# Attention pipeline on the tensor engine: the query and key projections of a later head are issued separately, around the score matmuls

A Trainium2 kernel in raw Bass, reviewed for correctness before it was run.

## The reference

~~~python
import numpy as np
import jax
import jax.numpy as jnp
def _softmax(x, axis=-1):
    return jax.nn.softmax(x, axis=axis)
def _gelu(x):
    return jax.nn.gelu(x, approximate=True)
def _silu(x):
    return jax.nn.silu(x)
def _sigmoid(x):
    return jax.nn.sigmoid(x)
def _layernorm(x, axis=-1, eps=1e-05):
    m = jnp.mean(x, axis=axis, keepdims=True)
    v = jnp.var(x, axis=axis, keepdims=True)
    return (x - m) / jnp.sqrt(v + eps)
def _scatter_add(tgt, idx, src, axis=0):
    return tgt.at[idx].add(src)
def _segment_sum(src, seg, n):
    return jax.ops.segment_sum(src, seg, n)
kernel_name = 'mk_seq_preln_d1_jaxref_r8_c5e590'
def setup_inputs(seed: int=0):
    np.random.seed(seed)
    _w = jnp.asarray
    def _L0_attn_setup():
        import jax, jax.numpy as jnp
        import numpy as np
        MIN_TIMESCALE = 1.0
        MAX_TIMESCALE = 10000.0
        def llama_rope(x):
            B, S, N, H = x.shape
            half = H // 2
            fraction = 2.0 * jnp.arange(0, half, dtype=jnp.float32) / H
            timescale = MIN_TIMESCALE * (MAX_TIMESCALE / MIN_TIMESCALE) ** fraction
            position = jnp.arange(S, dtype=jnp.float32)[None, :, None, None]
            sinusoid = position / timescale[None, None, None, :]
            sin, cos = (jnp.sin(sinusoid), jnp.cos(sinusoid))
            xr = x.astype(jnp.float32).reshape(B, S, N, half, 2)
            x1, x2 = (xr[..., 0], xr[..., 1])
            r1 = x1 * cos - x2 * sin
            r2 = x2 * cos + x1 * sin
            out = jnp.stack((r1, r2), axis=-1).reshape(B, S, N, H)
            return out.astype(x.dtype)
        key = jax.random.key(seed)
        kx, kq, kk, kv, ko = jax.random.split(key, 5)
        B, S, D, N, H = (4, 256, 256, 16, 128)
        x = jax.random.normal(kx, (B, S, D), dtype=jnp.float32)
        wq = jax.random.normal(kq, (D, N, H), dtype=jnp.float32) / np.sqrt(D)
        wk = jax.random.normal(kk, (D, N, H), dtype=jnp.float32) / np.sqrt(D)
        wv = jax.random.normal(kv, (D, N, H), dtype=jnp.float32) / np.sqrt(D)
        wo = jax.random.normal(ko, (N, H, D), dtype=jnp.float32) / np.sqrt(N * H)
        return {'x': x, 'wq': wq, 'wk': wk, 'wv': wv, 'wo': wo}
    _L0_attn_in = _L0_attn_setup()
    def _L0_ffn_setup():
        import jax, jax.numpy as jnp
        import numpy as np
        B, S, H = (2, 256, 256)
        E, I, K = (8, 176, 2)
        SHARED_I = 176 * 2
        def _moe_forward(hidden_states, gate_w, w1, w3, w2, sw1, sw3, sw2):
            x = hidden_states.reshape(-1, H)
            T = x.shape[0]
            logits = x @ gate_w.T
            scores = jax.nn.softmax(logits, axis=-1)
            topk_w, topk_idx = jax.lax.top_k(scores, K)
            topk_w = topk_w / jnp.sum(topk_w, axis=-1, keepdims=True)
            h = jnp.einsum('th,ehi->eti', x, w1)
            g = jnp.einsum('th,ehi->eti', x, w3)
            y_all = jnp.einsum('eti,eih->eth', jax.nn.silu(h) * g, w2)
            tok = jnp.arange(T)[:, None]
            y_sel = y_all[topk_idx, tok]
            y = jnp.sum(y_sel * topk_w[..., None], axis=1)
            shared = jax.nn.silu(x @ sw1) * (x @ sw3) @ sw2
            return (y + shared).reshape(hidden_states.shape)
        key = jax.random.key(seed)
        ks = jax.random.split(key, 8)
        s = 0.02
        return {'hidden_states': jax.random.normal(ks[0], (B, S, H), jnp.float32), 'gate_w': jax.random.normal(ks[1], (E, H), jnp.float32) * s, 'w1': jax.random.normal(ks[2], (E, H, I), jnp.float32) * s, 'w3': jax.random.normal(ks[3], (E, H, I), jnp.float32) * s, 'w2': jax.random.normal(ks[4], (E, I, H), jnp.float32) * s, 'sw1': jax.random.normal(ks[5], (H, SHARED_I), jnp.float32) * s, 'sw3': jax.random.normal(ks[6], (H, SHARED_I), jnp.float32) * s, 'sw2': jax.random.normal(ks[7], (SHARED_I, H), jnp.float32) * s}
    _L0_ffn_in = _L0_ffn_setup()
    _d = {'L0_attn_x': _L0_attn_in['x'], 'L0_attn_wq': _L0_attn_in['wq'], 'L0_attn_wk': _L0_attn_in['wk'], 'L0_attn_wv': _L0_attn_in['wv'], 'L0_attn_wo': _L0_attn_in['wo'], 'L0_ffn_gate_w': _L0_ffn_in['gate_w'], 'L0_ffn_w1': _L0_ffn_in['w1'], 'L0_ffn_w3': _L0_ffn_in['w3'], 'L0_ffn_w2': _L0_ffn_in['w2'], 'L0_ffn_sw1': _L0_ffn_in['sw1'], 'L0_ffn_sw3': _L0_ffn_in['sw3'], 'L0_ffn_sw2': _L0_ffn_in['sw2']}
    _x0 = _d['L0_attn_x']
    _d['L0_attn_x'] = jax.random.normal(jax.random.fold_in(jax.random.key(seed), 1), (8, 256, 256), dtype=_x0.dtype)
    del _x0
    return _d
def reference(L0_attn_x, L0_attn_wq, L0_attn_wk, L0_attn_wv, L0_attn_wo, L0_ffn_gate_w, L0_ffn_w1, L0_ffn_w3, L0_ffn_w2, L0_ffn_sw1, L0_ffn_sw3, L0_ffn_sw2):
    def _L0_attn_ref(x, wq, wk, wv, wo):
        import jax, jax.numpy as jnp
        import numpy as np
        MIN_TIMESCALE = 1.0
        MAX_TIMESCALE = 10000.0
        def llama_rope(x):
            B, S, N, H = x.shape
            half = H // 2
            fraction = 2.0 * jnp.arange(0, half, dtype=jnp.float32) / H
            timescale = MIN_TIMESCALE * (MAX_TIMESCALE / MIN_TIMESCALE) ** fraction
            position = jnp.arange(S, dtype=jnp.float32)[None, :, None, None]
            sinusoid = position / timescale[None, None, None, :]
            sin, cos = (jnp.sin(sinusoid), jnp.cos(sinusoid))
            xr = x.astype(jnp.float32).reshape(B, S, N, half, 2)
            x1, x2 = (xr[..., 0], xr[..., 1])
            r1 = x1 * cos - x2 * sin
            r2 = x2 * cos + x1 * sin
            out = jnp.stack((r1, r2), axis=-1).reshape(B, S, N, H)
            return out.astype(x.dtype)
        q = jnp.einsum('bsd,dnh->bsnh', x, wq)
        k = jnp.einsum('bsd,dnh->bsnh', x, wk)
        v = jnp.einsum('bsd,dnh->bsnh', x, wv)
        q = llama_rope(q)
        k = llama_rope(k)
        head_dim = q.shape[-1]
        q = q / jnp.sqrt(jnp.asarray(head_dim, q.dtype))
        S = q.shape[1]
        logits = jnp.einsum('bqnh,bknh->bnqk', q, k)
        causal = jnp.tril(jnp.ones((S, S), dtype=bool))
        logits = jnp.where(causal[None, None, :, :], logits, jnp.asarray(-1e+30, logits.dtype))
        probs = jax.nn.softmax(logits.astype(jnp.float32), axis=-1).astype(v.dtype)
        attn = jnp.einsum('bnqk,bknh->bqnh', probs, v)
        return jnp.einsum('bqnh,nhd->bqd', attn, wo)
    def _L0_ffn_ref(hidden_states, gate_w, w1, w3, w2, sw1, sw3, sw2):
        import jax, jax.numpy as jnp
        import numpy as np
        B, S, H = (2, 256, 256)
        E, I, K = (8, 176, 2)
        SHARED_I = 176 * 2
        def _moe_forward(hidden_states, gate_w, w1, w3, w2, sw1, sw3, sw2):
            x = hidden_states.reshape(-1, H)
            T = x.shape[0]
            logits = x @ gate_w.T
            scores = jax.nn.softmax(logits, axis=-1)
            topk_w, topk_idx = jax.lax.top_k(scores, K)
            topk_w = topk_w / jnp.sum(topk_w, axis=-1, keepdims=True)
            h = jnp.einsum('th,ehi->eti', x, w1)
            g = jnp.einsum('th,ehi->eti', x, w3)
            y_all = jnp.einsum('eti,eih->eth', jax.nn.silu(h) * g, w2)
            tok = jnp.arange(T)[:, None]
            y_sel = y_all[topk_idx, tok]
            y = jnp.sum(y_sel * topk_w[..., None], axis=1)
            shared = jax.nn.silu(x @ sw1) * (x @ sw3) @ sw2
            return (y + shared).reshape(hidden_states.shape)
        return _moe_forward(hidden_states, gate_w, w1, w3, w2, sw1, sw3, sw2)
    x = L0_attn_x
    x = x + _L0_attn_ref(_layernorm(x, axis=-1), L0_attn_wq, L0_attn_wk, L0_attn_wv, L0_attn_wo)
    x = x + _L0_ffn_ref(_layernorm(x, axis=-1), L0_ffn_gate_w, L0_ffn_w1, L0_ffn_w3, L0_ffn_w2, L0_ffn_sw1, L0_ffn_sw3, L0_ffn_sw2)
    return x
_drawn_inputs = setup_inputs
def setup_inputs(seed=0):
    import zlib
    import numpy as np
    out = dict(_drawn_inputs(seed))
    spreads = {}
    factors = {'L0_ffn_gate_w': 6.691,
     'L0_ffn_w1': 5.867,
     'L0_ffn_w3': 5.818,
     'L0_ffn_w2': 5.807,
     'L0_ffn_sw1': 2.949,
     'L0_ffn_sw3': 2.915,
     'L0_ffn_sw2': 2.91}
    for name, (base, spread) in spreads.items():
        noise = np.random.default_rng([zlib.crc32(name.encode()), seed]).standard_normal(out[name].shape)
        drawn = base * np.exp(spread * noise) if base else spread * noise
        out[name] = jnp.asarray(drawn.astype(out[name].dtype))
    for name, factor in factors.items():
        out[name] = (out[name] * factor).astype(out[name].dtype)
    return out
~~~

## The kernel before

This version passed the check below.

Parts that the change does not touch are left out, as marked.

~~~python
from contextlib import ExitStack
import itertools
import numpy as np
import concourse.bass as bass
from concourse import mybir
F32 = mybir.dt.float32
F32R = mybir.dt.float32r
I32 = mybir.dt.int32
ALU = mybir.AluOpType
ACT = mybir.ActivationFunctionType
AX = mybir.AxisListType
P = 128
B, S, D = 8, 256, 256
N, H = 16, 128
DC = D // P
ST = S // P
G, GH = 4, 4
GW = GH * H
NT = B * ST
E, I = 8, 176
SI = 2 * I
UW = 2 * I
EPS = 1e-5
MASKED = -1e30
SCALE = float(H) ** -0.5
BIG = 3.0e38
NSTAGE = 5
CH = 512
EARLY = 6 * DC
WHOLE = N
X_AFTER = [15, 17, 19, 21, 23, 25, 27]
GE = 3 * DC * GW
NU = E + 2
SB = 3
S_TAIL = SI - (SB - 1) * P
E_TAIL = I - P
TOP = 2
PAIRS = TOP * B * S
NJ = (PAIRS - E) // P + E
REGION = B * S + P
XROWS = E * REGION + E * P
S1 = 4
SEQS = 7
NF = (TOP * SEQS * S - E * (P - 1) + P - 1) // P
NL = NJ - NF
NM = max(NF, NL)
TURN, GATE, RANK = 3, 4, 9
BY_POOL = 12
XSLOTS = 4
ESLOTS, NEAR = 12, 4
YSLOTS = 8
RP = 8
RAW = 1
WARM, AGAIN = 25, 8
RW = D + 1
DCONST = E * E + 16 + 2 * NM + E
def build(nc, x, wq, wk, wv, wo, gate_w, w1, w3, w2, sw1, sw3, sw2, cos_t, sin_t, mask_t, ident_t,
          order_t, base_t, own_t, route_t, plan_t, zero_t, out):
    ctx = ExitStack()
    with ctx:
        def sb(name, shape, dt=F32):
            return ctx.enter_context(nc.sbuf_tensor(name, shape, dt))
        def sem(name):
            return ctx.enter_context(nc.semaphore(name))
# ... lines 65 to 119 left out
        US = 2 * DC * UW
        ups_s = [whl[0][:, b * US:(b + 1) * US].rearrange("p (u c m) -> p u c m", u=2, c=DC) for b in range(2)]
        d0 = 2 * US
        DE = 4 * D
        downs_e = whl[0][:, d0:d0 + E * DE].rearrange("p (e k m) -> p e k m", e=E, k=2)
        UE = 2 * DC * UW
# ... lines 126 to 164 left out
        xs_d = nc.dram_tensor("rows_by_expert", (XROWS, RW), F32, kind="Internal").ap()
        res_d = nc.dram_tensor("results_by_token", (PAIRS + E * (S + P), D), F32, kind="Internal").ap()
        w_d = nc.dram_tensor("weights_split", (2, P, G * GE), F32, kind="Internal").ap()
        xt_d = nc.dram_tensor("rows_transposed", (B, P, ST * D), F32, kind="Internal").ap()
        bank = [ctx.enter_context(nc.psum_tensor(f"bank{a}", [P, 512], F32)) for a in range(8)]
# ... lines 170 to 222 left out
        v_lo = sem("v_lo")
        qk_ps = sem("qk_ps")
        rope_mul = sem("rope_mul")
        rope_add = sem("rope_add")
# ... lines 227 to 344 left out
        NATT = len(pieces)
        kept_at = []
        def add_kept(loads, width, places):
            pair = len(kept_at) % 2
            parts = [stage[:, RAW + 2 * pair + b, :].bitcast(F32R)[:, 0:width] for b in range(2)]
            add_piece(loads, [(lambda t: t[:, 0:width], parts[0], parts[1])])
            kept_at.append([(stage[0:r, RAW + 2 * pair + b, at:at + n], w_d[a, q:q + r, to:to + n])
                            for b, at, n, r, a, q, to in places])
# ... lines 353 to 374 left out
        NP = len(pieces)
        def kept_count(k):
            return sum(16 * len(kept_at[m]) for m in range(k % 2, k + 1, 2))
        def slot_of(n):
            return n % NSTAGE if n < NATT else 0
        def user_before(n):
            return max((m for m in range(n) if slot_of(m) == slot_of(n)), default=None)
        staged_count, total = [], [0] * NSTAGE
        for n, (loads, _) in enumerate(pieces):
            total[slot_of(n)] += 16 * len(loads)
            staged_count.append(total[slot_of(n)])
        FIRST, LAST = 0, B - 1
        def split_schedule():
            heads = [(FIRST, h) for h in range(10) for _ in range(2)]
            heads += [(b, h) for b in range(1, LAST) for h in (0, 2, 4, 8, 10)]
            assert len(heads) == NP - EARLY
            plan = {}
            for n, where in enumerate(heads, EARLY):
                plan.setdefault(where, []).append(n)
            return plan
        plan = split_schedule()
        def split_now(b, h):
            return plan.get((b, h), [])
        def wait(eng, s, value):
            if not isinstance(value, int) or value > 0:
                eng.wait_ge(s, value)
        def rope_sum(eng, h):
            a = h % 2
            eng.tensor_tensor(roped[:, a], rope_cos[:, a], rope_sin[:, a], ALU.add).then_inc(rope_add, 1)
        block = ctx.enter_context(nc.Block())
        @block.sync
        def _(sp):
            x_t = x.rearrange("b (t p) d -> p (b t) d", p=P)
            sp.dma_start(resid[:, 0:ST, :], x_t[:, 0:ST, :]).then_inc(x_in, 16)
            sp.dma_start(ident[:, :], ident_t).then_inc(ident_in, 16)
            def rows_in(t):
                if t >= XSLOTS:
                    sp.wait_ge(xs_lo, t - XSLOTS + 1)
                sp.wait_ge(xt_stored, 16 * (t // ST + 1))
                src = xt_d[t // ST][:, t % ST * D:(t % ST + 1) * D].rearrange("p (c s) -> p c s", c=DC)
                sp.dma_start(xs_slot[t % XSLOTS], src).then_inc(xs_in[t % XSLOTS], 16)
            cleared_parts = []
            def clear(k, half):
                wait(sp, cleared, 16 * len(cleared_parts))
                rows, some = slice(k * S, min((k + 1) * S, REGION)), slice(half * E // 2, (half + 1) * E // 2)
                here = xs_d[0:E * REGION, :].rearrange("(e r) d -> e r d", e=E)[some, rows, :]
                zero = zero_t[0:E * S, :].rearrange("(e r) d -> e r d", e=E)[some]
                sp.dma_start(here, zero[:, 0:rows.stop - rows.start, :]).then_inc(cleared, 16)
                cleared_parts.append((k, half))
            def piece_in(n):
                m = user_before(n)
                if m is not None:
                    sp.wait_ge(w_lo[lo_by(m)], lo_count(m + 1, lo_by(m)))
                for view, src in pieces[n][0]:
                    sp.dma_start(view(stage[:, slot_of(n), :]), src).then_inc(staged[slot_of(n)], 16)
            for n in range(NATT):
                piece_in(n)
                if n == 2:
                    for dst, src in ((cosn, cos_t), (sinn, sin_t)):
                        sp.dma_start(dst[:, :], src).then_inc(tables_in, 16)
                if n == 5:
                    sp.dma_start(mask[:, :], mask_t).then_inc(mask_in, 16)
                if n == 13:
                    sp.dma_start(xt2[:, 0:2, :], order_t).then_inc(order_in, 16)
                    sp.dma_start(route[:, :], route_t).then_inc(route_in, 16)
                    sp.dma_start(base[:, :], base_t).then_inc(route_in, 16)
                    sp.dma_start(own[:, :], own_t).then_inc(own_in, 16)
                    with nc.allow_non_contiguous_dma(reason="the router's 2048 weights are transposed"):
                        for c in range(DC):
                            sp.dma_start(gate_t[:, c, :], gate_w[:, c * P:(c + 1) * P].rearrange("e p -> p e")).then_inc(
                                route_in, 16)
                if n in X_AFTER:
                    b = 1 + X_AFTER.index(n)
                    sp.dma_start(resid[:, b * ST:(b + 1) * ST, :], x_t[:, b * ST:(b + 1) * ST, :]).then_inc(
                        x1_in if b == 1 else x_rest_in, 16)
            for lo, hi, part in ((E_TAIL, 64, 2), (E_TAIL, P, 3), (64 + E_TAIL, P, 2)):
                there = w_d[0, lo:hi, d0:d0 + E * DE].rearrange("p (e m) -> p e m", e=E)[:, :, part * D:(part + 1) * D]
                sp.dma_start(there, zero_t[0:(hi - lo) * E, 0:D].rearrange("(p e) d -> p e d", e=E)).then_inc(blank, 16)
            def keep(k):
                sp.wait_ge(w_lo[1], lo_count(NATT + k + 1, 1))
                for part, there in kept_at[k]:
                    sp.dma_start(there, part).then_inc(kept[k % 2], 16)
            parts_left = [(k, half) for k in range(B + 1) for half in range(2)]
            NK = NP - NATT
            clear(*parts_left.pop(0))
            clear(*parts_left.pop(0))
            piece_in(NATT)
            for k in range(NK):
                if k + 1 < NK:
                    piece_in(NATT + k + 1)
                keep(k)
                if 1 <= k % 5 <= 3 and parts_left:
                    clear(*parts_left.pop(0))
            assert not parts_left
            sp.wait_ge(cleared, 16 * len(cleared_parts))
            sp.dma_start(xs_d[E * REGION:XROWS, :], zero_t[E * S:, :]).then_inc(cleared, 16)
            CLEARED = 16 * (len(cleared_parts) + 1)
            def free(g):
                sp.wait_ge(qk_ps, LAST * N + (g + 1) * GH)
                sp.wait_ge(v_ps, LAST * 2 * G + 2 * (g + 1))
            def part_in(a, lo, hi, done):
                sp.dma_start(whl[a][:, lo:hi].bitcast(F32), w_d[a, :, lo:hi]).then_inc(done, 16)
            sp.wait_ge(blank, 48)
            for a in range(2):
                sp.wait_ge(kept[a], kept_count(NK - 2 + (NK + a) % 2))
            def tile_in(j):
                if j == NEAR:
                    sp.wait_ge(y_ps, B * N)
                if j >= ESLOTS:
                    sp.wait_ge(y_out[(j - ESLOTS) % YSLOTS], 16 * ((j - ESLOTS) // YSLOTS + 1))
                at = first_tiles[0:1, 1, j:j + 1] if j < NF else late_tiles[0:1, 1, j - NF:j - NF + 1]
                row = nc.values_load(at, engines=(mybir.EngineType.SP,), min_val=0,
                                     max_val=XROWS - P, skip_runtime_bounds_check_because="a tile of the list")
                sp.dma_start(x_slot[j % ESLOTS], xs_d[bass.ds(row, P), :]).then_inc(x_got[j % ESLOTS], 16)
            for g in range(G):
                if g == 2:
                    sp.wait_ge(gate_ps, LAST)
                    sp.wait_ge(xt_stored, 16 * LAST)
                    sp.dma_start(plan_at[0][:, 0:DCONST], plan_t).then_inc(first_plan_in, 16)
                free(g)
                if g == G - 1:
                    sp.wait_ge(rope_mul, B * N)
                    rows_in(1)
                    rows_in(2)
                    rows_in(3)
                if g == 0:
                    part_in(0, 0, d0, ups_in)
                else:
                    lo = max(0, 3 * g - 3)
                    part_in(0, d0 + lo * DE, d0 + min(3 * g, E) * DE, experts_in)
                part_in(1, 2 * g * UE, (2 * g + 2) * UE, experts_in)
                if g == 0:
                    rows_in(0)
            for b in range(2):
                part_in(b, ends[b], ends[b] + (SB - 1) * D, downs_in)
                sp.dma_start(downs_s[b][0:S_TAIL, SB - 1].bitcast(F32),
                             w_d[b, 0:S_TAIL, ends[b] + (SB - 1) * D:ends[b] + SB * D]).then_inc(downs_in, 16)
            sp.wait_ge(first_plan_done, 2)
            sp.wait_ge(scattered, 64 * SEQS)
            for j in range(NEAR):
                tile_in(j)
            sp.wait_ge(max_done[1], B * N)
            sp.dma_start(plan_at[1][:, 0:DCONST], plan_t).then_inc(plan_in, 16)
            for t in range(S1, S1 + XSLOTS):
                rows_in(t)
            for j in range(NEAR, NF):
                tile_in(j)
            sp.wait_ge(cleared, CLEARED)
            sp.wait_ge(scattered, 64 * B)
            sp.wait_ge(plan_done, 2)
            for j in range(NF, NJ):
                tile_in(j)
            def result_in(t):
                src = res_d[t * TOP * P:(t + 1) * TOP * P, :].rearrange("(p c) d -> p (c d)", c=TOP)
                sp.dma_start(back[t], src).then_inc(came[t], 16)
            soon = S1 + XSLOTS + 2
            for t in range(S1 + XSLOTS, soon):
                rows_in(t)
            for n in range(YSLOTS):
                sp.wait_ge(y_out[n], 16 * len(range(n, NJ, YSLOTS)))
            for t in range(NT):
                result_in(t)
                if t % 2 == 1 and soon + t // 2 < NT:
                    rows_in(soon + t // 2)
            out_t = out.rearrange("b (s p) d -> p (b s) d", p=P)
            for t in range(NT):
                if t < BY_POOL:
                    sp.wait_ge(fin_done, t + 1)
                else:
                    sp.wait_ge(ys_add, t + 1)
                sp.dma_start(out_t[:, t:t + 1, :], resid[:, t:t + 1, :]).then_inc(stored, 16)
            sp.wait_ge(stored, 16 * NT)
        @block.tensor
        def _(pe):
            def three(out, lhs, rhs, start, stop, more=False):
                for n, (a, b) in enumerate(((1, 0), (0, 0), (0, 1))):
                    mm = pe.matmul(out, lhs[a], rhs[b], start=start and n == 0, stop=stop and n == 2,
                                   skip_group_check=more)
                return mm
            def transpose_xn(b):
                pe.wait_ge(xn_done, b + 1)
                for c in range(DC):
                    for t in range(ST):
                        mm = pe.transpose(p_qk[0][:, c, t * P:(t + 1) * P],
                                          xn[:, t, c * P:(c + 1) * P], ident[:, :])
                mm.then_inc(xnt_ps, 1)
            def project(h, first=False):
                for m in range(2):
                    for c in range(DC):
                        if first and m == 0:
                            pe.wait_ge((first_lo, xnt_lo)[c], 1)
                            wait_pieces(pe, c + 1)
                        w = [wqk(m, b, h // GH, c, h % GH) for b in range(2)]
                        mm = three(p_qk[h % 2][:, m, :], w, [xnt[b][:, c] for b in range(2)],
                                   c == 0, c == DC - 1)
                mm.then_inc(qk_ps, 1)
            def values(unit, c, into=p_v):
                g, t = unit // 2, unit % 2
                mm = three(into[:, :], [xnt[b][:, c, t * P:(t + 1) * P] for b in range(2)],
                           [wvs(b, g)[:, c] for b in range(2)], c == 0, c == DC - 1)
                if c == DC - 1:
                    mm.then_inc(v_ps, 1)
            def scores(j):
                h, a = j % N, j % 2
                if j < WHOLE:
                    pe.wait_ge(rope_add, j + 1)
                else:
                    pe.wait_ge(qkt_lo, j + 1 - WHOLE)
                pe.matmul(p_s[a][:, 0, 0:P], roped[:, a, 0, 0:P], roped[:, a, 1, 0:P], start=True, stop=True)
                if j < WHOLE:
                    mm = pe.matmul(p_s[a][:, 1, :], roped[:, a, 0, P:2 * P], roped[:, a, 1, :], start=True, stop=True)
                else:
                    mm = three(p_s[a][:, 1, :], [qkt[a][b][:, 0, P:2 * P] for b in range(2)],
                               [qkt[a][b][:, 1, :] for b in range(2)], True, True)
                mm.then_inc(s_ps, 1)
            def transpose_probs(h):
                for k in range(3):
                    mm = pe.transpose(p_t[:, k, :], prob[h % 2][:, k * P:(k + 1) * P], ident[:, :])
                mm.then_inc(pt_ps, 1)
            def attend(h):
                g, cols = h // GH % 2, slice(h % GH * H, (h % GH + 1) * H)
                three(p_o[:, h % 2, :], [vbuf[g][b][:, cols] for b in range(2)],
                      [pts[b][:, :, :] for b in range(2)], True, False)
                pe.matmul(p_o[:, h % 2, P:2 * P], v_late[g][:, cols], pt_late[:, :], start=False,
                          stop=True).then_inc(o_ps, 1)
            def output(h):
                for t in range(ST):
                    mm = three(p_y[:, t, :], [att[h % 2][b][:, t * P:(t + 1) * P] for b in range(2)],
                               [wos(b)[:, h, :] for b in range(2)], h == 0 and t == 0,
                               h == N - 1 and t == ST - 1, more=True)
                mm.then_inc(y_ps, 1)
            def sequence(b):
                j0 = b * N
                soon = int(b is LAST)
                for h in range(12 if b is LAST else N):
                    pe.wait_ge(prob_done, j0 + h + 1)
                    transpose_probs(h)
                    if b is not LAST or h + 2 < N:
                        if b is not FIRST:
                            if h + soon == 6:
                                pe.wait_ge(xt2_cp, b)
                            if h + soon == 7:
                                pe.wait_ge(logit_done, b)
                            if h + soon == 12:
                                pe.wait_ge(place_done, 2 * b)
                        scores(j0 + h + 2)
                    if b is not LAST or h + 4 < N:
                        if h == 12:
                            pe.wait_ge(xnt_lo, b + 2)
                        if b is FIRST and h in (0, 2, 4, 6, 8, 10):
                            wait_pieces(pe, pieces_for("heads", h))
                        project((h + 4) % N)
                    unit = (2 + h // 2) % (2 * G)
                    def half_values():
                        if b is LAST and unit < 2:
                            return
                        if h % 4 == 0:
                            pe.wait_ge(v_hi, b * 8 + 2 + h // 2)
                        if h % 4 == 2:
                            pe.wait_ge(v_lo, b * 4 + 2 + h // 4)
                        if b is FIRST and h == 0:
                            pe.wait_ge(v_lo, 1)
                        if b is FIRST and h in (0, 1, 4, 5, 8, 9):
                            wait_pieces(pe, pieces_for("values", h))
                        values(unit, h % 2)
                    half_values()
                    if h == 11 and b is not LAST:
                        pe.wait_ge(rope_mul, j0 + 15)
                        transpose_xn(b + 1)
                    if b is not FIRST and h + soon == 5:
                        pe.wait_ge(max_done[1], j0 + h + 3)
                        gate_scores(b, soon)
                    pe.wait_ge(pt_lo, j0 + h + 1)
                    if h % GH == 0:
                        pe.wait_ge(v_lo, b * 4 + h // GH + 1)
                        pe.wait_ge(v_hi, b * 8 + 2 * (h // GH) + 2)
                    attend(h)
                    if b is not FIRST and h + soon == 10:
                        pe.wait_ge(max_done[1], j0 + h + 3)
                        ranks(b, soon)
                    if h >= 1 or b is not FIRST:
                        pe.wait_ge(o_lo, j0 + h)
                        if h == 1:
                            wait(pe, resid_done, b)
                        if b is FIRST and h % 2 == 1:
                            wait_pieces(pe, pieces_for("output", h - 1))
                        output((h - 1) % N)
                    if b is not FIRST and h + soon == 4:
                        pe.wait_ge(max_done[1], j0 + h + 3)
                        turn_rows(b, soon)
            def closing():
                j0 = LAST * N
                def probs(h):
                    pe.wait_ge(prob_done, j0 + h + 1)
                    transpose_probs(h)
                def attended(h):
                    pe.wait_ge(pt_lo, j0 + h + 1)
                    attend(h)
                def finished(h):
                    pe.wait_ge(o_lo, j0 + h + 1)
                    output(h)
                probs(12)
                scores(j0 + 14)
                up_s(0, 0)
                pe.wait_ge(v_lo, B * G)
                pe.wait_ge(v_hi, B * 2 * G)
                attended(12)
                finished(11)
                probs(13)
                up_s(0, 1)
                scores(j0 + 15)
                attended(13)
                finished(12)
                probs(14)
                up_s(1, 0)
                up_s(1, 1)
                attended(14)
                finished(13)
                probs(15)
                up_s(2, 0)
                finished(14)
                attended(15)
                up_s(2, 1)
                up_s(3, 0)
                finished(15)
            def turn_rows(n, a):
                pe.wait_ge(xn2_done, n)
                for t in range(ST):
                    for c in range(DC):
                        mm = pe.transpose(p_turn[a][:, t * DC + c, :], xn2[:, t, c * P:(c + 1) * P], ident[:, :])
                mm.then_inc(xt2_ps, 1)
            def gate_scores(n, a):
                pe.wait_ge(xt2_cp, n)
                for t in range(ST):
                    for c in range(DC):
                        mm = pe.matmul(p_gate[a][:, t, :], xt2[:, t * DC + c, :], gate_t[:, c, :], start=c == 0,
                                       stop=c == DC - 1)
                mm.then_inc(gate_ps, 1)
            def ranks(n, a):
                pe.wait_ge(routed, (n - 1) * RP + 5)
                pe.wait_ge(logit_done, n)
                pe.matmul(p_rank[a], order[:, 0, :], member[:, 0:ST * E], start=True, stop=False, skip_group_check=True)
                pe.matmul(p_rest[a], order[:, 1, :], member[:, :].rearrange("p (t e) -> p t e", e=E)[:, 0:3:2, :],
                          start=False, stop=True, skip_group_check=True).then_inc(rank_ps, 1)
            def up_s(t, u):
                if u == 0:
                    pe.wait_ge(xs_lo, t + 1)
                    if t == 0:
                        pe.wait_ge(rope_mul, B * N - 1)
                        pe.wait_ge(ups_in, 16)
                    elif t == 1:
                        pe.wait_ge(v_hi, B * 2 * G)
                    elif t == 2:
                        pe.wait_ge(max_done[1], B * N)
                    elif t == 3:
                        pe.wait_ge(sil_s_done, 1)
                    elif t == S1:
                        pe.wait_ge(acts_e_done, NJ - 1)
                    else:
                        pe.wait_ge(sil_s_done, t)
                elif t == 0:
                    pe.wait_ge(rope_mul, B * N)
                elif t == 1:
                    pe.wait_ge(max_done[1], B * N - 1)
                elif t == 2:
                    pe.wait_ge(pt_lo, B * N)
                elif t == 3:
                    pe.wait_ge(acts_s_done, 1)
                elif t == S1:
                    pe.wait_ge(acts_e_done, NJ)
                else:
                    pe.wait_ge(acts_s_done, t)
                for c in range(DC):
                    mm = three(p_us(t, u)[:, 0:UW], [xs_t[b][:, t % 2, c, :] for b in range(2)],
                               [ups_s[b][:, u, c, :] for b in range(2)], c == 0, c == DC - 1)
                mm.then_inc(us_ps, 1)
            def turn_s(t):
                pe.wait_ge(acts_s_done, t + 1)
                if t == 0:
                    pe.wait_ge(sil_s_done, 2)
                if t == 2:
                    pe.wait_ge(as_lo, 1)
                if t == 3:
                    pe.wait_ge(as_lo, 2)
                if t == S1:
                    pe.wait_ge(ae_lo, NJ)
                for k in range(SB):
                    r = min(P, SI - k * P)
                    mm = pe.transpose(p_as[t % 2][0:r, k, :], acts_s[:, t % 2, k * P:k * P + r], ident[:, :])
                mm.then_inc(as_ps, 1)
            def down_s(t):
                pe.wait_ge(as_lo, t + 1)
                if t == 0:
                    pe.wait_ge(sil_s_done, 3)
                    pe.wait_ge(downs_in, 64)
                if t == 1:
                    pe.wait_ge(acts_s_done, 3)
                if t == S1:
                    pe.wait_ge(ye_cp, NJ)
                elif t > 1:
                    pe.wait_ge(ys_add, t - 1)
                for k in range(SB):
                    r = min(P, SI - k * P)
                    mm = three(p_yy[t % 2][:, 0:D], [act_s[t % 2][b][0:r, k, :] for b in range(2)],
                               [downs_s[b][0:r, k, :] for b in range(2)], k == 0, k == SB - 1)
                mm.then_inc(ys_ps, 1)
            def turn_x(j):
                if j >= 1:
                    pe.wait_ge(xe_lo, j)
                pe.wait_ge(x_got[j % ESLOTS], 16 * (j // ESLOTS + 1))
                for c in range(DC):
                    mm = pe.transpose(p_xe[:, c, :], x_slot[j % ESLOTS][:, c * P:(c + 1) * P], ident[:, :])
                mm.then_inc(xe_ps, 1)
            def up_e(j, e):
                pe.wait_ge(xe_lo, j + 1)
                if j == 0:
                    pe.wait_ge(sil_s_done, S1)
                if j == 1:
                    pe.wait_ge(acts_s_done, S1)
                if j >= 2:
                    pe.wait_ge(acts_e_done, j - 1)
                for c in range(DC):
                    mm = three(p_ue[j % 2][:, 0:UW], [xe_t[b][:, j % 2, c, :] for b in range(2)],
                               [ups_e[b][:, bass.ds(e, 1), c, :] for b in range(2)], c == 0, c == DC - 1)
                mm.then_inc(ue_ps, 1)
            def turn_e(j):
                pe.wait_ge(acts_e_done, j + 1)
                for k in range(2):
                    mm = pe.transpose(p_as[j % 2][:, k, :], acts_e[:, j % 2, k * P:(k + 1) * P], ident[:, :])
                mm.then_inc(ae_ps, 1)
            def down_e(j, e):
                pe.wait_ge(ae_lo, j + 1)
                if j < 2:
                    pe.wait_ge(ys_add, S1)
                if j >= 2:
                    pe.wait_ge(ye_cp, j - 1)
                a = j % 2
                y = p_yy[a][:, 0:D]
                hi, lo = act_e[0][:, a, 0, :], act_e[1][:, a, 0, :]
                pe.matmul(y, hi, downs_e[:, bass.ds(e, 1), 0, 0:D], start=True, stop=False)
                pe.matmul(y, hi, downs_e[:, bass.ds(e, 1), 0, D:2 * D], start=False, stop=False)
                pe.matmul(y, lo, downs_e[:, bass.ds(e, 1), 0, 0:D], start=False, stop=False)
                both = act_e[0][0:64 + E_TAIL, a, 1, :]
                pe.matmul(y, both, downs_e[0:64 + E_TAIL, bass.ds(e, 1), 1, 0:D], start=False, stop=False)
                pe.matmul(y, both, downs_e[0:64 + E_TAIL, bass.ds(e, 1), 1, D:2 * D], start=False, stop=True).then_inc(ye_ps, 1)
            def tile_expert(j):
                if j == NF:
# ... lines 822 to 833 left out
            for c, done in enumerate((first_ps, xnt_ps)):
                pe.transpose(p_qk[c][:, 0, P:2 * P], xn[:, 1, c * P:(c + 1) * P], ident[:, :]).then_inc(done, 1)
            project(0, first=True)
            project(1)
            wait_pieces(pe, 4)
            for c in range(DC):
# ... lines 840 to 842 left out
            for h in range(2):
                scores(h)
                pe.wait_ge(rope_mul, h + 1)
                wait_pieces(pe, 6)
                project(h + 2)
                if h == 0:
                    for c in range(DC):
# ... lines 850 to 906 left out
        def _(dve):
# ... lines 908 to 963 left out
            def sequence(b):
                j0 = b * N
                soon = int(b is LAST)
                for h in range(12 if b is LAST else N):
                    dve.wait_ge(pt_hi, j0 + h + 1)
                    probs_lo()
                    if b is not LAST or h + 1 < N:
                        dve.wait_ge(exp_done[1], j0 + h + 2)
                        invert((h + 1) % N)
                    if b is not LAST or h + 2 < N:
                        dve.wait_ge(s_ps, j0 + h + 3)
                        mask_and_max((h + 2) % N)
                    if b is not LAST or h + 4 < N:
                        dve.wait_ge(qk_ps, j0 + h + 5)
                        dve.wait_ge(rope_add, j0 + h + 3)
                        rope_cosines((h + 4) % N)
# ... lines 980 to 982 left out
                    if h == 11 and b is not LAST:
                        xnt_low(b + 1)
                    if h % 4 == 1 and (b is not LAST or h < 12):
                        dve.wait_ge(v_hi, b * 8 + 3 + h // 2)
                        value_lo((h // GH + 1) % G)
# ... lines 988 to 1086 left out
            def compare(n):
                dve.wait_ge(logit_done, n)
                scores = pair[:, 1, :].rearrange("p (t e) -> p t e", t=ST)
                for t in range(ST):
                    op = nc.vector.tensor_tensor(above[:, t], scores[:, t, None, :].to_broadcast([P, E, E]),
                                                 scores[:, t, :, None].to_broadcast([P, E, E]), ALU.is_gt)
                op.then_inc(above_done, 1)
            def rows_rank(n):
# ... lines 1095 to 1230 left out
            def rope(h):
                dve.wait_ge(qk_ps, h + 1)
                rope_cosines(h)
                rope_sines(h)
# ... lines 1235 to 1244 left out
            dve.wait_ge(rope_add, 1)
            dve.wait_ge(qk_ps, 3)
            rope_cosines(2)
            dve.wait_ge(exp_done[1], 1)
# ... lines 1249 to 1321 left out
        def _(act):
# ... lines 1323 to 1352 left out
            def sequence(b):
                j0 = b * N
                soon = int(b is LAST)
                for h in range(12 if b is LAST else N):
                    act.wait_ge(pt_ps, j0 + h + 1)
                    nc.scalar.copy(pt_late[:, :], p_t[:, 2, :])
                    nc.scalar.copy(pts[0][:, :, :], p_t[:, 0:2, :]).then_inc(pt_hi, 1)
                    if (b is not LAST or h + 3 < N) and j0 + h + 3 >= WHOLE:
                        act.wait_ge(rope_add, j0 + h + 4)
                        qkt_high((h + 3) % N)
                    if b is not LAST or h + 1 < N:
                        act.wait_ge(inv_done, j0 + h + 2)
                        normalise((h + 1) % N)
                    if b is not LAST or h + 2 < N:
                        exps(j0 + h + 2, (h + 2) % N)
                    if h == 11 and b is not LAST:
                        xnt_high(b + 1)
                    if b is LAST and h == 11:
                        rows_high(0)
                    if h % 2 == 1 and (b is not LAST or h < 12):
                        act.wait_ge(v_ps, b * 8 + 3 + h // 2)
                        values_hi((2 + h // 2) % 8)
# ... lines 1375 to 1424 left out
            def rows_high(t):
                act.wait_ge(xs_in[t % XSLOTS], 16 * (t // XSLOTS + 1))
                if t == 0:
                    act.wait_ge(qk_ps, B * N)
                    act.wait_ge(v_ps, B * 2 * G)
                if t >= 2:
# ... lines 1431 to 1538 left out
        def _(pool):
# ... lines 1540 to 1548 left out
            def sequence(b):
                j0 = b * N
                soon = int(b is LAST)
                for h in range(13 if b is LAST else N):
                    if b is not LAST or h + 3 < N - 1:
                        pool.wait_ge(rope_mul, j0 + h + 4)
                        pool.wait_ge(s_ps, j0 + h + 2)
# ... lines 1556 to 1559 left out
                    if b is not FIRST:
# ... lines 1561 to 1568 left out
                        if h == 15:
                            second_place(b)
                    if (b is not LAST or h + 3 < N) and j0 + h + 3 >= WHOLE:
                        pool.wait_ge(qkt_hi, j0 + h + 4 - WHOLE)
                        low((h + 3) % N)
# ... lines 1574 to 1747 left out
_INS = ["L0_attn_x", "L0_attn_wq", "L0_attn_wk", "L0_attn_wv", "L0_attn_wo", "L0_ffn_gate_w", "L0_ffn_w1",
        "L0_ffn_w3", "L0_ffn_w2", "L0_ffn_sw1", "L0_ffn_sw3", "L0_ffn_sw2"]
def kernel(**inputs):
    import concourse.bacc as _bacc
    from concourse.bass_utils import run_bass_kernel_spmd as _run
    nc = _bacc.Bacc("TRN2", target_bir_lowering=False, num_devices=1)
    arrays, args = {}, []
    for name, a in [(n, inputs[n]) for n in _INS] + list(shape_constants().items()):
        a = np.ascontiguousarray(a)
        arrays[f"in_{name}"] = a
        args.append(nc.dram_tensor(f"in_{name}", a.shape, mybir.dt.from_np(a.dtype), kind="ExternalInput").ap())
    args.append(nc.dram_tensor("out_x", (B, S, D), F32, kind="ExternalOutput").ap())
# ... lines 1760 to 1763 left out
~~~

## The change

The change gives the tensor engine independent work to do while a head's rotated queries and keys are still being finished on other engines. `project` takes a `parts` argument, so that in each trip the query half of head h+4 is issued before `scores(j0 + h + 2)` and the key half after it. The head is still announced once on `qk_ps`, after the key half. The arithmetic and the buffers are unchanged; only the issue order in `sequence` moves.

~~~diff
--- before.py
+++ after.py
@@ -557,18 +557,19 @@
                     for t in range(ST):
                         mm = pe.transpose(p_qk[0][:, c, t * P:(t + 1) * P],
                                           xn[:, t, c * P:(c + 1) * P], ident[:, :])
                 mm.then_inc(xnt_ps, 1)
-            def project(h, first=False):
-                for m in range(2):
+            def project(h, parts=(0, 1), first=False):
+                for m in parts:
                     for c in range(DC):
                         if first and m == 0:
                             pe.wait_ge((first_lo, xnt_lo)[c], 1)
                             wait_pieces(pe, c + 1)
                         w = [wqk(m, b, h // GH, c, h % GH) for b in range(2)]
                         mm = three(p_qk[h % 2][:, m, :], w, [xnt[b][:, c] for b in range(2)],
                                    c == 0, c == DC - 1)
-                mm.then_inc(qk_ps, 1)
+                if parts[-1] == 1:
+                    mm.then_inc(qk_ps, 1)
             def values(unit, c, into=p_v):
                 g, t = unit // 2, unit % 2
                 mm = three(into[:, :], [xnt[b][:, c, t * P:(t + 1) * P] for b in range(2)],
                            [wvs(b, g)[:, c] for b in range(2)], c == 0, c == DC - 1)
@@ -616,15 +617,18 @@
                             if h + soon == 7:
                                 pe.wait_ge(logit_done, b)
                             if h + soon == 12:
                                 pe.wait_ge(place_done, 2 * b)
-                        scores(j0 + h + 2)
                     if b is not LAST or h + 4 < N:
                         if h == 12:
                             pe.wait_ge(xnt_lo, b + 2)
                         if b is FIRST and h in (0, 2, 4, 6, 8, 10):
                             wait_pieces(pe, pieces_for("heads", h))
-                        project((h + 4) % N)
+                        project((h + 4) % N, (0,))
+                    if b is not LAST or h + 2 < N:
+                        scores(j0 + h + 2)
+                    if b is not LAST or h + 4 < N:
+                        project((h + 4) % N, (1,))
                     unit = (2 + h // 2) % (2 * G)
                     def half_values():
                         if b is LAST and unit < 2:
                             return
~~~

## The check

The check is the build for the chip, then a run in the instruction-level simulator with its race detector on. The run must end, and the outputs must be finite and agree with the reference within bounds. The ways it can end:

A. it passes
B. a data race: two accesses to the same memory (SBUF, PSUM or DRAM) that nothing orders, a PSUM bank conflict among them
C. a semaphore race: a wait that different increments can meet, or an increment or clear that is not ordered with a wait and can change what the wait sees
D. deadlock or hang: instructions wait on each other for ever, whether the build finds the cycle, the simulator stops, or the run times out
E. NaN or inf turns up in an output or on the way
F. wrong values: finite, but they differ from the reference by more than the check allows
G. a read of memory that was never written or still holds another tile's data, or an access out of bounds
H. the build refuses the kernel: no space, an operand or instruction that the hardware rules do not allow, or a check of the builder such as low-precision accumulation
I. the chip stops the program with an error

## The review, before the run

**Counts.** `if parts[-1] == 1` gives one `qk_ps` increment per head: `(0,)` gives none, while `(1,)` and the default `(0, 1)` give one each. The prologue calls `project(0, first=True)`, `project(1)` and `project(h + 2)` keep their meaning, since `first` is passed by keyword. Both new guards use the old conditions, so no score or projection is lost at the end of `LAST`.

**PSUM accumulation.** `p_qk[h % 2]` holds 2 x 256 fp32, one bank. The query group is closed before the key group starts. The scores in between go to `p_s`, another bank. The key group's start clears written-bits but not data. Safe.

**Borrowed score banks.** The waits on `xt2_cp`, `logit_done` and `place_done` still stand before `scores`. Safe.

**Deadlock.** Two waits now stand before the scores.
- At h = 12, `pe.wait_ge(xnt_lo, b + 2)` needs `xnt_high` and `xnt_low`, which run in trip 11 of ACT and DVE. Those need scores up to head 13 and `qk_ps` up to head 15, both issued in PE trip 11. Nothing there needs head 14's scores.
- `wait_pieces(pe, pieces_for("heads", h))` now precedes scores h+2. With `EARLY` = 12 and two pieces per trip, an order of need puts the pieces for h = 2, 4, 6, 8, 10 about two trips earlier. The list itself is not shown, but a cycle looks unlikely.

**Reuse of `p_qk`, the main risk.** `project(h+4)` overwrites the bank of head h+2, which DVE reads in `rope_cosines` and `rope_sines`. Before the change, `scores(j0 + h + 2)` came first. Its `pe.wait_ge(rope_add, j + 1)`, or later `qkt_lo`, implied that those reads were over. The query half now runs ahead of that wait, and no `rope_mul` wait replaces it. What remains in the trip itself, at every h, is `pe.wait_ge(prob_done, j0 + h + 1)`.

- Steady state: `prob_done` for head h comes from ACT's normalise, which waits on `inv_done` from DVE's `invert(h)` in trip h-1. DVE's rope of head h+2 is in trip h-2, earlier in its in-order queue. This holds if the sines are in the same trip as `rope_cosines`; those lines are not shown. Safe by that chain.
- Sequence change: h = 12 is covered by `xnt_lo`, together with `rope_mul, j0 + 15` before `transpose_xn`. At h = 13, head 15's rope is in DVE trip 11 and `invert(13)` in trip 12. Safe.
- First sequence, h = 1: head 3's rope belongs to the DVE prologue, while `invert(1)` is in trip 0. Safe.
- First sequence, h = 0: `project(4, (0,))` writes `p_qk[0]`, which holds head 2. The only general guard is `prob_done >= 1`, which leads back to `invert(0)`. The DVE prologue reads `dve.wait_ge(qk_ps, 3)`, `rope_cosines(2)`, `dve.wait_ge(exp_done[1], 1)`. A wait for head 0's exponentials directly after the cosines suggests that `invert(0)` follows, with `rope_sines(2)` only after it. If so, ACT can normalise head 0 and PE can transpose it while DVE still reads bank `p_qk[0]`. Nothing orders that read against the new query matmuls.

Two things could still close this gap. The weight-piece wait at h = 0 might depend on DVE or Pool work issued after head 2's rope. ACT might also run head 1's exponentials before normalising head 0. Neither is visible. By order of need, the pieces for heads 4 and 5 are numbers 6 and 7 of the early twelve, probably split before head 2's rope ends.

The skill page "PSUM — Partial Sum Buffer" says a TensorE write and a VectorE read of one bank and quadrant at the same time collide, so the half of the bank being written is no defence.

**SBUF.** `roped` is guarded by DVE's `s_ps` wait, which is unchanged. Between sequences, `xnt` is rewritten only after `transpose_xn`, behind both halves of head 15. Safe.

**Numerics and build.** Same matmuls, shapes and operands. No new allocation.

Least trust: trip 0 of the first sequence, where the query half overwrites head 2's bank.

A 0.34, B 0.57, C 0.01, D 0.04, E 0.01, F 0.02, G 0.005, H 0.003, I 0.002

Forecast: B

## The result

The version failed with a data race.

~~~text
PsumBankConflict: PSUM bank conflict (core 0): PE WRITE(bank0) and the earlier DVE READ(bank0) both use PSUM bank 0, partitions 0-31, and nothing orders them: the earlier instruction is DVE instruction #28 and engine PE is only synchronized with DVE instructions through #26. Two engines may not access one 2048-byte PSUM bank within the same 32-partition quadrant at the same time, reads included and whether or not their bytes overlap (here partitions 0-63 on DVE and 0-127 on PE): the bank is one single-ported RAM per partition and the hardware does not arbitrate. On trn2 the NEFF runs to completion and NRT reports TRAINIUM_NC_ERROR_TYPE_PSUM_COLLISION (NRT_EXEC_COMPLETED_WITH_ERR, code 1004), a colliding read can return corrupted data and a colliding Activation or DVE write is mostly dropped; measured for every pairing of a PE write, an Activation read or write and a DVE read or write in one block, clean across quadrants and across banks. Order the two with a semaphore wait, or put them on different banks. (neuron-cc's scheduler fences such pairs, in a pass concourse does not run; Tile serializes the accesses to each PSUM bank.)
Prior Instruction I-9330 : DVE TensorTensor out=[dt.float32@work_set+181248:[[2816, 64], [1, 512]]] in=[dt.float32@bank0_set:[[512, 64], [1, 512]], dt.float32@sinn_set+16384:[[256, 64], [0, 2], [1, 256]]] op=AluOpType.mult  update:S[rope_mul]++1
Current Instruction I-989 :  PE Matmult wait:S[w_lo_pool]>=5 out=[dt.float32@bank0_set:[[512, 128], [1, 256]]] in=[dt.float32r@xnt_hi_set:[[512, 128], [1, 256]], dt.float32r@w_lo_set+3072:[[16384, 128], [1, 128]]] start_tensor_calc=True stop_tensor_calc=False tile_size=(128, 128) tile_position=(0, 0) 
~~~

## The repair

A later version passed the same check. Against the failing version:

~~~diff
--- before.py
+++ after.py
@@ -617,18 +617,19 @@
                             if h + soon == 7:
                                 pe.wait_ge(logit_done, b)
                             if h + soon == 12:
                                 pe.wait_ge(place_done, 2 * b)
                     if b is not LAST or h + 4 < N:
                         if h == 12:
                             pe.wait_ge(xnt_lo, b + 2)
                         if b is FIRST and h in (0, 2, 4, 6, 8, 10):
                             wait_pieces(pe, pieces_for("heads", h))
+                        pe.wait_ge(rope_mul, j0 + h + 3)
                         project((h + 4) % N, (0,))
                     if b is not LAST or h + 2 < N:
                         scores(j0 + h + 2)
                     if b is not LAST or h + 4 < N:
                         project((h + 4) % N, (1,))
                     unit = (2 + h // 2) % (2 * G)
                     def half_values():
                         if b is LAST and unit < 2:
                             return
~~~

## Why

**What the change removed.** `project(h+4)` writes `p_qk[h % 2]`, the bank that held head h+2. Before the change, `scores(j0 + h + 2)` came first, and its `pe.wait_ge(rope_add, j + 1)`, or `pe.wait_ge(qkt_lo, j + 1 - WHOLE)` later, kept PE back until head h+2 had been rotated and summed. That wait was meant for the score operands (`roped`, later `qkt` too), but it also guarded the reuse of the projection bank. The change issues `project((h + 4) % N, (0,))` ahead of the scores, so the query half leaves the guard behind. The key half still comes after it.

**How the message arises.** The PE instruction writes columns 0-255 of bank 0 with `start_tensor_calc=True`, from `w_lo_set` and `xnt_hi_set`. That is the first matmul of a query half, because `three` begins with `(1, 0)`. Its wait, `S[w_lo_pool]>=5`, is on a weight-splitting count, and in `sequence` only the first sequence waits for pieces. The weight offset 3072 equals `GE`, which fits group 1, head 4. The layout in `wqk` is left out, so this is support rather than proof. Head 4 is projected at h = 0.

The DVE instruction multiplies bank 0 by `sinn` and updates `rope_mul`, so it is the instruction that ends a head's rope products. Head 0's products are behind the prologue's `pe.wait_ge(rope_mul, h + 1)`, and head 1 uses the other bank. In trip 0 that leaves head 2. The bytes overlap as well: DVE reads all 512 columns on 64 partitions, and PE overwrites 256 of those columns.

At that point PE has passed `pe.wait_ge(prob_done, j0 + h + 1)` with value 1 and the wait for pieces. The tool says this orders PE behind DVE only through #26, while the read is #28. In the DVE prologue `rope_cosines(2)` is followed by `dve.wait_ge(exp_done[1], 1)`. Head 0's inversion standing between head 2's cosines and sines would fit the numbers, but those lines are left out.

**The repair.** `pe.wait_ge(rope_mul, j0 + h + 3)` stands just before the query half. With one `rope_mul` increment per head, the count j0+h+3 is reached when head h+2's products are done. At h = 0 the value is 3, which covers heads 0, 1 and 2. At h = 13 it is j0+16, which covers head 15. At h = 14 and 15 it names heads 0 and 1 of the next sequence, the previous users of those banks.

This is a cure, because the wait is on the completion of the very read that collided. It is also earlier than the old `rope_add` wait, since the sum follows the products, so the query half can still be issued before the sum is ready. The repair is that one line. The `parts` argument and the single `qk_ps` increment stay and have nothing to do with the fault. Passing with them unchanged also shows that the reorder does not deadlock.

**Not settled.** The run stopped at its first conflict. Whether later trips were also unordered, or were covered through `prob_done` and DVE's in-order queue, is not shown. Which DVE instruction is #26 is not shown either.

## On a chip

Yes, if the two overlap in time: by the skill page "PSUM — Partial Sum Buffer", a TensorE write and a VectorE read of one bank and quadrant raise a collision error, and the read mostly returns wrong data. The printed access patterns also share bytes, so a matmul that lands before the read would put the later head's query sums, partial or whole, into head 2's rotation. How the timing falls on a real chip is not shown.

## The review in hindsight

The forecast was right. The deciding step asked what the moved wait had guarded besides its own operand: "The query half now runs ahead of that wait, and no `rope_mul` wait replaces it." The review then checked `prob_done` trip by trip instead of trusting it everywhere. It singled out h = 0, where head 2's rope belongs to the DVE prologue. The tool message fits that place, and the repair adds a wait on the semaphore the review named.

Two escapes were left open because their lines are left out. The run closes both. The reported matmul carries the weight-piece wait itself, `S[w_lo_pool]>=5`, and is still unordered. PE's total knowledge of DVE stops at #26, two short of the read. The review's finding that later trips were safe through DVE's queue order is neither confirmed nor refuted, since only the first conflict was reported.

## What to carry to other kernels

When an instruction is moved ahead of a wait, list everything that wait ordered, not only the operands of the instruction it stood beside; here a wait for the score inputs also protected the reuse of a projection bank. For a PSUM bank used in turn, find the last reader of the previous tenant on each engine that reads it, and the wait that orders the new write behind that read. Check the first trips separately, because the prologue may order engines differently from the loop body. Writing only half of a bank's columns is no protection, since a collision is judged by bank and quadrant.
